# A change to a kernel

A Trainium2 kernel in Tile for eight cores. Each change is traced through the code before it is run; then its result is given, and at the end why.

## The inputs

From the reference program:

~~~python
kernel_name = 'mk_xattn_ffn_d2_seqx_r8_87a907'
~~~

The reference program's inputs, by name, type and shape, before any split over the cores:

~~~text
x: bfloat16 [16, 128, 128]
ctx_1024: bfloat16 [16, 128, 128]
L0_xattn_Wq: bfloat16 [128, 128]
L0_xattn_bq: bfloat16 [128]
L0_xattn_Wk: bfloat16 [128, 128]
L0_xattn_bk: bfloat16 [128]
L0_xattn_Wv: bfloat16 [128, 128]
L0_xattn_bv: bfloat16 [128]
L0_xattn_Wo: bfloat16 [128, 128]
L0_xattn_bo: bfloat16 [128]
L0_ffn_gate_w: bfloat16 [128, 8]
L0_ffn_gate_b: bfloat16 [8]
L0_ffn_w1: bfloat16 [8, 128, 512]
L0_ffn_b1: bfloat16 [8, 512]
L0_ffn_w2: bfloat16 [8, 512, 128]
L0_ffn_b2: bfloat16 [8, 128]
L0_ffn_ws1: bfloat16 [128, 512]
L0_ffn_bs1: bfloat16 [512]
L0_ffn_ws2: bfloat16 [512, 128]
L0_ffn_bs2: bfloat16 [128]
L1_xattn_Wq: bfloat16 [128, 1024]
L1_xattn_Wk: bfloat16 [128, 1024]
L1_xattn_Wv: bfloat16 [128, 1024]
L1_xattn_Wo: bfloat16 [1024, 128]
L1_xattn_bo: bfloat16 [128]
L1_ffn_Wg: bfloat16 [8, 128]
L1_ffn_W1: bfloat16 [8, 352, 128]
L1_ffn_W2: bfloat16 [8, 352, 128]
L1_ffn_W3: bfloat16 [8, 128, 352]
~~~

## The kernel

This version passes the check below. Lines that stand in the diff are not repeated here, as marked.

~~~python
from contextlib import ExitStack
from concourse import mybir
_B = ("core_a", "core_b", "hbm")
def input_shard_spec():
    return {
        "x": (_B, None, None),
        "ctx_1024": (_B, None, None),
        "L1_ffn_W1": (_B, None, None),
        "L1_ffn_W2": (_B, None, None),
        "L1_ffn_W3": (_B, None, None),
    }
def kernel(tc, ins, outs):
    nc = tc.nc
    dt = mybir.dt
    f32, f16, bf16 = dt.float32, dt.float16, dt.bfloat16
    AF = mybir.ActivationFunctionType
    ALU = mybir.AluOpType
    X, XY = mybir.AxisListType.X, mybir.AxisListType.XY
    PE, DVE, ACT, POOL, SP = nc.tensor, nc.vector, nc.scalar, nc.gpsimd, nc.sync
    with ExitStack() as es:
        cp = es.enter_context(tc.sbuf_pool(name="const", bufs=1))
        wp = es.enter_context(tc.sbuf_pool(name="work", bufs=2))
        pp = es.enter_context(tc.psum_pool(name="psum", bufs=1))
        def C(shape, d, name):
            return cp.tile(shape, d, name=name)
        def ps(name, b, d=f32):
            return pp.tile([128, 512 if d == f32 else 1024], d, name=name, tag=f"bank{b}", bufs=4)
        x_bf = C([128, 2, 128], bf16, "x_bf")
        ctx_bf = C([128, 2, 128], bf16, "ctx_bf")
        wq0 = C([128, 128], bf16, "wq0")
        wk0 = C([128, 128], bf16, "wk0")
        wv0 = C([128, 128], bf16, "wv0")
        wo0 = C([128, 128], bf16, "wo0")
        w1 = C([128, 9, 512], bf16, "w1")
        w2 = C([128, 9, 4, 128], bf16, "w2")
        wq1 = C([128, 1024], bf16, "wq1")
        wk1 = C([128, 1024], bf16, "wk1")
# ... lines 38 to 43 stand in the diff
        e3 = C([128, 352], bf16, "e3")
# ... lines 45 to 58 stand in the diff
        idh = C([128, 128], f16, "idh")
        nid = C([128, 128], bf16, "nid")
        sel = C([128, 16, 4, 8], bf16, "sel")
# ... lines 62 to 118 stand in the diff
            pw = ps("pwk", 1)
            PE.matmul(pw[:], lhsT=wk0[:], rhs=selv, start=True, stop=True)
            DVE.tensor_copy(wkT[:], pw[:])
            pc = ps("pc", 1, bf16)
# ... lines 123 to 182 stand in the diff
                    wta[:].rearrange("p e a f -> p e (a f)"),
                    wtm[:].rearrange("p a f -> p (a f)"),
                    remote_sem=recv,
# ... lines 186 to 215 stand in the diff
            DVE.bn_aggr(out=mv[:], in_=st[:])
            ve = W([128, 1], f32, name + "ve")
# ... lines 218 to 286 stand in the diff
                PE.matmul(po[:, k * 9 : k * 9 + 9], lhsT=pT[:, i, :], rhs=vaug[:, b, k, :], start=True, stop=True)
            po3 = po[:, 0:144].rearrange("p (s d) -> p s d", s=16)
            r = W([128, 16], f32, "a0r")
            DVE.reciprocal(r[:], po3[:, :, 8])
            o = W([128, 128], f32, "a0on")
            DVE.tensor_tensor(
                out=o[:].rearrange("p (g j d) -> p j g d", g=4, j=4),
                in0=po3[:, :, 0:8].rearrange("p (j g) d -> p j g d", j=4),
# ... lines 295 to 345 stand in the diff
                    ph[:].rearrange("p (c t) -> p c t", c=4),
                    lhsT=V[:],
                    rhs=idb[:, 32 + 4 * e : 36 + 4 * e].unsqueeze(2).to_broadcast([128, 4, 128]),
                    start=True,
                    stop=False,
                )
                for c in range(4):
                    PE.matmul(
                        ph[:, c * 128 : (c + 1) * 128], lhsT=w1[:, e, c * 128 : (c + 1) * 128], rhs=hTh[:], start=False, stop=c == 3
                    )
# ... lines 356 to 390 stand in the diff
                for i in range(4):
# ... lines 392 to 400 stand in the diff
                    for i in range(4):
                        n = half * 8 + r_ * 4 + i
                        assert slots[n] == (r_, half * 4 + i)
                        PE.matmul(
                            po[:, i * 65 : i * 65 + 65], lhsT=pT[:, n, :], rhs=v1[:, b, 2 * (half * 4 + i) + r_, :], start=True, stop=True
                        )
                    po3 = po[:, 0:260].rearrange("p (c d) -> p c d", c=4)
                    r = W([128, 4], f32, "a1r")
                    DVE.reciprocal(r[:], po3[:, :, 64])
# ... lines 410 to 496 stand in the diff
                cc.remote_dma_broadcast_einops(every[b][:], xo[b][:], remote_sem=cc.sems[b], repeat="R p f -> S p R f")
                cc.wait_inc(cc.sems[b], 16, acquire=[every[b][:]])
                SP.dma_start(out=ov[b], in_=every[b][:])
~~~

## The check

Each version is built for the chip and then run in the instruction-level simulator with its race detector on. The run must end, and the outputs must be finite and agree with the reference within bounds. A version can fail by a data race, a semaphore race, a deadlock, NaN or inf, wrong values, a read of memory that it has not written, or a refusal by the build. The simulator fills memory that was never written with NaN and refuses most reads of bytes that still belong to an earlier tile. Tile gives a tile its slot at its first write; tiles of one tag take their slots in the order in which the code first writes them, while other ready work may be reordered; a deadlock over slots is found when the kernel is built.

## Change 1, to the kernel above

~~~diff
--- before.py
+++ after.py
@@ -38,6 +38,7 @@
         wv1 = C([128, 1024], bf16, "wv1")
         wo1 = C([128, 8, 128], bf16, "wo1")
         gw = C([128, 8], bf16, "gw")
+        VA = C([128, 128], bf16, "VA")
         V = C([128, 128], bf16, "V")
         e1 = C([128, 3, 128], bf16, "e1")
         e2 = C([128, 3, 128], bf16, "e2")
@@ -45,14 +46,6 @@
         bqk = C([128, 2], bf16, "bqk")
         row = lambda k: ins[k][:].rearrange("(o d) -> o d", o=1)
         col = lambda k: ins[k][:].rearrange("(d o) -> d o", o=1)
-        SP.dma_start(out=x_bf[:], in_=ins["x"][:].rearrange("b t d -> t b d"))
-        ACT.dma_start(out=wq0[:], in_=ins["L0_xattn_Wq"][:])
-        SP.dma_start(out=ctx_bf[:], in_=ins["ctx_1024"][:].rearrange("b t d -> t b d"))
-        ACT.dma_start(out=wk0[:], in_=ins["L0_xattn_Wk"][:])
-        SP.dma_start(out=bqk[:, 0:1], in_=col("L0_xattn_bq"))
-        ACT.dma_start(out=bqk[:, 1:2], in_=col("L0_xattn_bk"))
-        SP.dma_start(out=wv0[:], in_=ins["L0_xattn_Wv"][:])
-        ACT.dma_start(out=wo0[:], in_=ins["L0_xattn_Wo"][:])
         ones = C([128, 128], f32, "ones")
         id32 = C([128, 128], f32, "id32")
         idb = C([128, 128], bf16, "idb")
@@ -62,57 +55,72 @@
         msk = C([128, 4], f32, "msk")
         nhalf = C([128, 1], f32, "nhalf")
         bpad = C([128, 512], bf16, "bpad")
-        POOL.memset(V[:], 0.0)
+        vaug = C([128, 2, 16, 9], f16, "vaug")
+        wtm = C([128, 3, 384], bf16, "wtm")
+        wta = C([128, 8, 3, 384], bf16, "wta")
+        v1 = C([128, 2, 16, 65], f16, "v1")
+        marr = [[C([128, 128], bf16, f"marr{i}{h}") for h in range(2)] for i in range(4)]
+        carr = [C([128, 128], f16, f"carr{i}") for i in range(2)]
+        selv = sel[:].rearrange("p a k d -> p (a k d)")
+        SP.dma_start(out=x_bf[:], in_=ins["x"][:].rearrange("b t d -> t b d"))
+        ACT.dma_start(out=wq0[:], in_=ins["L0_xattn_Wq"][:])
+        SP.dma_start(out=ctx_bf[:], in_=ins["ctx_1024"][:].rearrange("b t d -> t b d"))
+        ACT.dma_start(out=wk0[:], in_=ins["L0_xattn_Wk"][:])
         DVE.memset(ones[:], 1.0)
         DVE.memset(nhalf[:], -0.5)
+        DVE.memset(sel[:], 0.0)
         POOL.affine_select(
             out=id32[:], in_=ones[:], pattern=[[-1, 128]], compare_op=ALU.is_equal, fill=0.0, base=0, channel_multiplier=1
         )
-        DVE.memset(sel[:], 0.0)
         DVE.memset(bpad[:], 0.0)
-        DVE.tensor_copy(idb[:], id32[:])
-        DVE.tensor_copy(
-            sel[:, :, 0:3, :],
-            idb[:].rearrange("p (a d) -> p a d", d=8).unsqueeze(2).to_broadcast([128, 16, 3, 8]),
-        )
-        DVE.tensor_copy(idh[:], id32[:])
-        DVE.tensor_scalar(nid[:], id32[:], -1.0, None, op0=ALU.mult)
-        DVE.tensor_reduce(
-            out=msk[:], in_=id32[:].rearrange("p (j k d) -> p k j d", j=4, k=4), axis=XY, op=ALU.add, negate=True
-        )
-        selv = sel[:].rearrange("p a k d -> p (a k d)")
-        POOL.dma_start(out=V[2:3, :], in_=row("L0_xattn_bv"))
-        POOL.dma_start(out=V[3:4, :], in_=row("L0_xattn_bo"))
-        POOL.dma_start(out=V[6:7, 0:8], in_=row("L0_ffn_gate_b"))
-        POOL.dma_start(out=V[32:64, :], in_=ins["L0_ffn_b1"][:].rearrange("e (c p) -> (e c) p", c=4))
-        POOL.dma_start(out=V[64:68, :], in_=ins["L0_ffn_bs1"][:].rearrange("(c p) -> c p", c=4))
-        POOL.dma_start(out=V[4:5, :], in_=row("L0_ffn_bs2"))
-        POOL.dma_start(out=V[8:16, :], in_=ins["L0_ffn_b2"][:])
-        POOL.dma_start(out=V[5:6, :], in_=row("L1_xattn_bo"))
-        POOL.dma_start(out=V[16:24, :], in_=ins["L1_ffn_Wg"][:])
-        SP.dma_start(out=gw[:], in_=ins["L0_ffn_gate_w"][:])
+        DVE.memset(VA[:], 0.0)
+        POOL.memset(V[:], 0.0)
+        SP.dma_start(out=bqk[:, 0:1], in_=col("L0_xattn_bq"))
+        SP.dma_start(out=bqk[:, 1:2], in_=col("L0_xattn_bk"))
+        SP.dma_start(out=wv0[:], in_=ins["L0_xattn_Wv"][:])
+        SP.dma_start(out=wo0[:], in_=ins["L0_xattn_Wo"][:])
+        SP.dma_start(out=VA[2:3, :], in_=row("L0_xattn_bv"))
+        SP.dma_start(out=VA[3:4, :], in_=row("L0_xattn_bo"))
+        SP.dma_start(out=wk1[:], in_=ins["L1_xattn_Wk"][:])
+        SP.dma_start(out=wv1[:], in_=ins["L1_xattn_Wv"][:])
         SP.dma_start(out=e1[:, 0:2, :], in_=ins["L1_ffn_W1"][0, 0:256, :].rearrange("(c p) d -> p c d", c=2))
         SP.dma_start(out=e1[0:96, 2, :], in_=ins["L1_ffn_W1"][0, 256:352, :])
         SP.dma_start(out=e2[:, 0:2, :], in_=ins["L1_ffn_W2"][0, 0:256, :].rearrange("(c p) d -> p c d", c=2))
         SP.dma_start(out=e2[0:96, 2, :], in_=ins["L1_ffn_W2"][0, 256:352, :])
         SP.dma_start(out=e3[:], in_=ins["L1_ffn_W3"][0])
+        SP.dma_start(out=w1[:, 8, :], in_=ins["L0_ffn_ws1"][:])
+        SP.dma_start(out=w2[:, 8], in_=ins["L0_ffn_ws2"][:].rearrange("(c p) d -> p c d", c=4))
         for e0, e1_ in ((0, 2), (2, 5), (5, 8)):
             SP.dma_start(out=w1[:, e0:e1_, :], in_=ins["L0_ffn_w1"][e0:e1_].rearrange("e d h -> d e h"))
             SP.dma_start(out=w2[:, e0:e1_], in_=ins["L0_ffn_w2"][e0:e1_].rearrange("e (c p) d -> p e c d", c=4))
-        SP.dma_start(out=w1[:, 8, :], in_=ins["L0_ffn_ws1"][:])
-        SP.dma_start(out=w2[:, 8], in_=ins["L0_ffn_ws2"][:].rearrange("(c p) d -> p c d", c=4))
-        SP.dma_start(out=wk1[:], in_=ins["L1_xattn_Wk"][:])
-        SP.dma_start(out=wv1[:], in_=ins["L1_xattn_Wv"][:])
         SP.dma_start(out=wq1[:], in_=ins["L1_xattn_Wq"][:])
         SP.dma_start(out=wo1[:], in_=ins["L1_xattn_Wo"][:].rearrange("(c p) d -> p c d", c=8))
         def rowsel(i, n):
             return idb[:, i : i + 1].to_broadcast([128, n])
-        wqT = C([128, 512], f32, "wqT")
+        wqT = C([128, 512], bf16, "wqT")
         wkT = C([128, 512], bf16, "wkT")
         wvT = C([128, 128], bf16, "wvT")
         woT = C([128, 128], f32, "woT")
         ctxT = C([128, 2, 128], bf16, "ctxT")
-        def prep():
+        kaug = C([128, 4, 256], f16, "kaug")
+        khi = C([128, 4, 256], f16, "khi")
+        wg = C([128, 8], f32, "wg")
+        gwf = C([128, 8], f32, "gwf")
+        k1 = C([128, 2, 8, 128], f16, "k1")
+        warm = C([128, 1], f32, "warm")
+        def consts():
+            ACT.activation(warm[:], nhalf[:], AF.Exp)
+            DVE.tensor_copy(idb[:], id32[:])
+            DVE.tensor_copy(
+                sel[:, :, 0:3, :],
+                idb[:].rearrange("p (a d) -> p a d", d=8).unsqueeze(2).to_broadcast([128, 16, 3, 8]),
+            )
+            DVE.tensor_reduce(
+                out=msk[:], in_=id32[:].rearrange("p (j k d) -> p k j d", j=4, k=4), axis=XY, op=ALU.add, negate=True
+            )
+            DVE.tensor_copy(idh[:], id32[:])
+            DVE.tensor_scalar(nid[:], id32[:], -1.0, None, op0=ALU.mult)
+        def prep_q():
             pw = ps("pwq", 0)
             PE.matmul(pw[:], lhsT=wq0[:], rhs=selv, start=True, stop=True)
             ACT.copy(wqT[:], pw[:])
@@ -123,60 +131,67 @@
             for b in range(2):
                 PE.transpose(pc[:, b * 128 : (b + 1) * 128], ctx_bf[:, b, :], idb[:])
             DVE.tensor_copy(ctxT[:], pc[:, 0:256].rearrange("p (b t) -> p b t", b=2))
+        def prep_b():
             pb = ps("pb", 0)
             PE.matmul(pb[0:2, :], lhsT=bqk[:], rhs=selv, start=True, stop=True)
-            DVE.tensor_copy(bpad[0:2, :], pb[0:2, :])
+            ACT.copy(bpad[0:2, :], pb[0:2, :])
+        def pool_late():
+            for m in marr[0] + marr[1]:
+                POOL.memset(m[:], 0.0)
+            POOL.memset(vaug[:], 1.0)
+            POOL.dma_start(out=gw[:], in_=ins["L0_ffn_gate_w"][:])
+            POOL.dma_start(out=V[6:7, 0:8], in_=row("L0_ffn_gate_b"))
+            POOL.dma_start(out=V[32:64, :], in_=ins["L0_ffn_b1"][:].rearrange("e (c p) -> (e c) p", c=4))
+            POOL.dma_start(out=V[64:68, :], in_=ins["L0_ffn_bs1"][:].rearrange("(c p) -> c p", c=4))
+            POOL.dma_start(out=V[4:5, :], in_=row("L0_ffn_bs2"))
+            POOL.dma_start(out=V[8:16, :], in_=ins["L0_ffn_b2"][:])
+            POOL.dma_start(out=V[5:6, :], in_=row("L1_xattn_bo"))
+            POOL.dma_start(out=V[16:24, :], in_=ins["L1_ffn_Wg"][:])
+            POOL.memset(v1[:], 1.0)
+            POOL.memset(wtm[:], 0.0)
+            for m in carr:
+                POOL.memset(m[:], 0.0)
+                POOL.memset(m[:, 4:5], 1.0)
+        def k0(gg):
+            pk = ps("pk", gg)
+            for k in range(2):
+                g = 2 * gg + k
+                o = pk[:, k * 256 : (k + 1) * 256]
+                PE.matmul(o, lhsT=wkT[:, g * 128 : (g + 1) * 128], rhs=ctxT[:].rearrange("p b t -> p (b t)"), start=True, stop=False)
+                PE.matmul(o, lhsT=bpad[:, g * 128 : (g + 1) * 128], rhs=rowsel(1, 256), start=False, stop=True)
+            pk3 = pk[:].rearrange("p (g t) -> p g t", g=2)
+            sl = slice(2 * gg, 2 * gg + 2)
+            ACT.copy(khi[:, sl, :], pk3)
+            DVE.scalar_tensor_tensor(out=kaug[:, sl, :], in0=khi[:, sl, :], scalar=msk[:, 2:3], in1=pk3, op0=ALU.mult, op1=ALU.add)
+        def wvo():
             pw2 = ps("pw2", 1)
             PE.matmul(pw2[:, 0:128], lhsT=wv0[:], rhs=idb[:], start=True, stop=True)
             PE.matmul(pw2[:, 128:256], lhsT=wo0[:], rhs=idb[:], start=True, stop=True)
             ACT.copy(wvT[:], pw2[:, 0:128])
             ACT.copy(woT[:], pw2[:, 128:256])
-        kaug = C([128, 4, 256], f16, "kaug")
-        khi = C([128, 4, 256], f16, "khi")
-        vaug = C([128, 2, 16, 9], f16, "vaug")
-        POOL.memset(vaug[:], 1.0)
-        def kv0():
-            for gg in range(2):
-                pk = ps("pk", gg)
-                for k in range(2):
-                    g = 2 * gg + k
-                    o = pk[:, k * 256 : (k + 1) * 256]
-                    PE.matmul(o, lhsT=wkT[:, g * 128 : (g + 1) * 128], rhs=ctxT[:].rearrange("p b t -> p (b t)"), start=True, stop=False)
-                    PE.matmul(o, lhsT=bpad[:, g * 128 : (g + 1) * 128], rhs=rowsel(1, 256), start=False, stop=True)
-                pk3 = pk[:].rearrange("p (g t) -> p g t", g=2)
-                sl = slice(2 * gg, 2 * gg + 2)
-                ACT.copy(khi[:, sl, :], pk3)
-                DVE.scalar_tensor_tensor(out=kaug[:, sl, :], in0=khi[:, sl, :], scalar=msk[:, 2:3], in1=pk3, op0=ALU.mult, op1=ALU.add)
+        def v0():
             for b in range(2):
                 pv0 = ps("pv0", b)
                 PE.matmul(pv0[:, 0:128], lhsT=ctxT[:, b, :], rhs=wvT[:], start=True, stop=False)
-                PE.matmul(pv0[:, 0:128], lhsT=rowsel(2, 128), rhs=V[:], start=False, stop=True)
+                PE.matmul(pv0[:, 0:128], lhsT=rowsel(2, 128), rhs=VA[:], start=False, stop=True)
                 ACT.copy(
                     vaug[:, b].rearrange("p (j g) d -> p j g d", j=4)[:, :, :, 0:8],
                     pv0[:, 0:128].rearrange("p (g j d) -> p j g d", g=4, j=4),
                 )
-        wg = C([128, 8], f32, "wg")
-        gwf = C([128, 8], f32, "gwf")
-        wtm = C([128, 3, 384], bf16, "wtm")
-        wta = C([128, 8, 3, 384], bf16, "wta")
-        POOL.memset(wtm[:], 0.0)
-        def experts():
-            pv = ps("pv", 0, bf16)
-            PE.transpose(pv[:, 0:128], V[:], idb[:])
-            DVE.tensor_copy(wg[:], pv[:, 16:24])
-            DVE.tensor_copy(gwf[:], gw[:])
+        def experts(b):
             for a, e in enumerate((e1, e2)):
-                pt = ps("pte", a, bf16)
+                pt = ps("pte", b, bf16)
                 for c in range(3):
                     n = 128 if c < 2 else 96
                     PE.transpose(pt[:, c * 128 : c * 128 + n], e[0:n, c, :], idb[0:n, 0:n])
                 ACT.copy(wtm[:, a, 0:352], pt[:, 0:352])
-            pt = ps("pte", 0, bf16)
+            pt = ps("pte", b, bf16)
             for c in range(3):
                 n = 128 if c < 2 else 96
                 PE.transpose(pt[0:n, c * 128 : (c + 1) * 128], e3[:, c * 128 : c * 128 + n], idb[:])
             ACT.copy(wtm[:, 2, 0:256], pt[:, 0:256])
             ACT.copy(wtm[0:96, 2, 256:384], pt[0:96, 256:384])
+        def share():
             with tc.collective(replica_groups=[list(range(8))], shared_outs=[wta[:]], sems=1) as cc:
                 (recv,) = cc.sems
                 cc.remote_dma_broadcast_einops(
@@ -186,30 +201,23 @@
                     repeat="R p f -> S p R f",
                 )
                 cc.wait_inc(recv, 16, acquire=[wta[:]])
-        k1 = C([128, 2, 8, 128], f16, "k1")
-        v1 = C([128, 2, 16, 65], f16, "v1")
-        POOL.memset(v1[:], 1.0)
-        def kv1():
-            for b in range(2):
-                for hf in range(2):
-                    p = ps("pk1", b)
-                    for i in range(4):
-                        c = hf * 4 + i
-                        PE.matmul(p[:, i * 128 : (i + 1) * 128], lhsT=wk1[:, c * 128 : (c + 1) * 128], rhs=ctxT[:, b, :], start=True, stop=True)
-                    ACT.copy(k1[:, b, hf * 4 : hf * 4 + 4], p[:].rearrange("p (c t) -> p c t", c=4))
-                    p = ps("pv1", b)
-                    PE.matmul(p[:], lhsT=ctxT[:, b, :], rhs=wv1[:, hf * 512 : (hf + 1) * 512], start=True, stop=True)
-                    ACT.copy(v1[:, b, hf * 8 : hf * 8 + 8, 0:64], p[:].rearrange("p (h d) -> p h d", h=8))
-        marr = [C([128, 128], bf16, f"marr{i}") for i in range(4)]
-        for m in marr:
-            POOL.memset(m[:], 0.0)
-        carr = [C([128, 128], f16, f"carr{i}") for i in range(2)]
-        for m in carr:
-            POOL.memset(m[:], 0.0)
-            POOL.memset(m[:, 4:5], 1.0)
+        def wgs():
+            pv = ps("pv", 0, bf16)
+            PE.transpose(pv[:, 0:128], V[:], idb[:])
+            DVE.tensor_copy(wg[:], pv[:, 16:24])
+            DVE.tensor_copy(gwf[:], gw[:])
+        def kv1(b, hf):
+            p = ps("pk1", b)
+            for i in range(4):
+                c = hf * 4 + i
+                PE.matmul(p[:, i * 128 : (i + 1) * 128], lhsT=wk1[:, c * 128 : (c + 1) * 128], rhs=ctxT[:, b, :], start=True, stop=True)
+            ACT.copy(k1[:, b, hf * 4 : hf * 4 + 4], p[:].rearrange("p (c t) -> p c t", c=4))
+            p = ps("pv1", b)
+            PE.matmul(p[:], lhsT=ctxT[:, b, :], rhs=wv1[:, hf * 512 : (hf + 1) * 512], start=True, stop=True)
+            ACT.copy(v1[:, b, hf * 8 : hf * 8 + 8, 0:64], p[:].rearrange("p (h d) -> p h d", h=8))
         def W(shape, d, name):
             return wp.tile(shape, d, name=name)
-        def layernorm(xin, d, name):
+        def ln_stats(xin, name):
             st = W([128, 6], f32, name + "st")
             DVE.bn_stats(out=st[:], in_=xin)
             mv = W([128, 2], f32, name + "mv")
@@ -218,69 +226,92 @@
             POOL.tensor_scalar(ve[:], mv[:, 1:2], 1e-5, None, op0=ALU.add)
             rs = W([128, 1], f32, name + "rs")
             POOL.tensor_tensor(out=rs[:], in0=ve[:], in1=nhalf[:], op=ALU.pow)
+            return mv, rs
+        def ln_apply(xin, mv, rs, d, name):
             h = W([128, 128], d, name + "h")
             DVE.tensor_scalar(h[:], xin, mv[:, 0:1], rs[:, 0:1], op0=ALU.subtract, op1=ALU.mult)
             return h
-        def attn_weights(name, qa, ka, b, layer, m, scale):
+        def attn_weights(name, qa, ka, b, layer, ms, scale, res):
             rows = 32 if layer == 0 else 64
             pT = W([128, 16, 128], f16, name + "pT")
             if layer == 0:
                 bk = [(j, [(g, 36 * j + g) for g in range(4)]) for j in range(4)]
             else:
                 bk = [(n % 2, [(c, 64 * (n % 2) + c) for c in range(4 * (n // 2), 4 * (n // 2) + 4)]) for n in range(4)]
-            for n0 in range(0, 4, 2):
+            def smax(h):
                 ss = [ps(name + "s", b) for _ in range(2)]
                 for i in range(4):
                     for n in range(2):
-                        t, hs = bk[n0 + n]
+                        t, hs = bk[2 * h + n]
                         sl = slice(t * rows, (t + 1) * rows)
                         PE.matmul(ss[n][:, i * 128 : (i + 1) * 128], lhsT=qa[sl, hs[i][0], :], rhs=ka(sl, hs[i][0]), start=True, stop=True)
                 for n in range(2):
-                    mc = bk[n0 + n][1][0][1]
+                    mc = bk[2 * h + n][1][0][1]
                     DVE.tensor_reduce(
-                        out=m[:, mc : mc + 4], in_=ss[n][:].rearrange("p (g t) -> p g t", g=4), axis=X, op=ALU.max
+                        out=ms[h][:, mc : mc + 4], in_=ss[n][:].rearrange("p (g t) -> p g t", g=4), axis=X, op=ALU.max
                     )
-            pm = ps(name + "pm", b, bf16)
-            PE.transpose(pm[:, 0:128], m[:], idb[:])
-            mT = W([128, 128], bf16, name + "mT")
-            ACT.copy(mT[:], pm[:, 0:128])
-            slots = []
-            for n0 in range(0, 4, 2):
+            def sexp(h):
+                pm = ps(name + "pm", b, bf16)
+                PE.transpose(pm[:, 0:128], ms[h][:], idb[:])
+                mT = W([128, 128], bf16, name + "mT")
+                ACT.copy(mT[:], pm[:, 0:128])
                 ss = [ps(name + "st", b) for _ in range(2)]
                 for i in range(4):
                     for n in range(2):
-                        t, hs = bk[n0 + n]
+                        t, hs = bk[2 * h + n]
+                        sl = slice(t * rows, (t + 1) * rows)
+                        PE.matmul(ss[n][:, i * 128 : (i + 1) * 128], lhsT=ka(sl, hs[i][0]), rhs=qa[sl, hs[i][0], :], start=True, stop=False)
                         g, mc = hs[i]
-                        sl = slice(t * rows, (t + 1) * rows)
-                        o = ss[n][:, i * 128 : (i + 1) * 128]
-                        PE.matmul(o, lhsT=ka(sl, g), rhs=qa[sl, g, :], start=True, stop=False)
-                        PE.matmul(o, lhsT=nid[sl, mc : mc + 1].to_broadcast([rows, 128]), rhs=mT[sl, :], start=False, stop=True)
+                        PE.matmul(
+                            ss[n][:, i * 128 : (i + 1) * 128],
+                            lhsT=nid[sl, mc : mc + 1].to_broadcast([rows, 128]),
+                            rhs=mT[sl, :],
+                            start=False,
+                            stop=True,
+                        )
                 for n in range(2):
-                    ACT.activation(
-                        pT[:, 4 * (n0 + n) : 4 * (n0 + n) + 4, :], ss[n][:].rearrange("p (h t) -> p h t", h=4), AF.Exp, scale=scale
-                    )
-                    slots += [(bk[n0 + n][0], g) for g, _ in bk[n0 + n][1]]
-            return pT, slots
-        xs = [None, None]
-        def attn0(b):
-            h = layernorm(x_bf[:, b, :], f32, "a0")
+                    k = 4 * (2 * h + n)
+                    ACT.activation(pT[:, k : k + 4, :], ss[n][:].rearrange("p (h t) -> p h t", h=4), AF.Exp, scale=scale)
+            smax(0)
+            yield name + "max0"
+            smax(1)
+            yield name + "max1"
+            sexp(0)
+            yield name + "exp0"
+            sexp(1)
+            yield name + "exp1"
+            res["pT"] = pT
+            res["slots"] = [(t, g) for t, hs in bk for g, _ in hs]
+        def attn0(b, st):
+            mv, rs = ln_stats(x_bf[:, b, :], "a0")
+            yield "a0ln"
+            h = ln_apply(x_bf[:, b, :], mv, rs, f32, "a0")
+            yield "a0h"
             p = ps("a0t", b)
             PE.transpose(p[:, 0:128], h[:], id32[:])
-            hT = W([128, 128], f32, "a0hT")
-            ACT.copy(hT[:], p[:, 0:128])
+            hhi = W([128, 128], bf16, "a0hhi")
+            ACT.copy(hhi[:], p[:, 0:128])
+            hlo = W([128, 128], bf16, "a0hlo")
+            DVE.tensor_tensor(out=hlo[:], in0=p[:, 0:128], in1=hhi[:], op=ALU.subtract)
+            yield "a0t"
             pq = ps("a0q", b)
             for g in range(4):
                 o = pq[:, g * 128 : (g + 1) * 128]
-                PE.matmul(o, lhsT=wqT[:, g * 128 : (g + 1) * 128], rhs=hT[:], start=True, stop=False)
+                w = wqT[:, g * 128 : (g + 1) * 128]
+                PE.matmul(o, lhsT=w, rhs=hhi[:], start=True, stop=False)
+                PE.matmul(o, lhsT=w, rhs=hlo[:], start=False, stop=False)
                 PE.matmul(o, lhsT=bpad[:, g * 128 : (g + 1) * 128], rhs=rowsel(0, 128), start=False, stop=True)
             pq3 = pq[:].rearrange("p (g t) -> p g t", g=4)
             qhi = W([128, 4, 128], f16, "a0qhi")
             ACT.copy(qhi[:], pq3)
             qa = W([128, 4, 128], f16, "a0qa")
             DVE.scalar_tensor_tensor(out=qa[:], in0=qhi[:], scalar=msk[:, 1:2], in1=pq3, op0=ALU.mult, op1=ALU.add)
-            pT, slots = attn_weights(
-                "a0", qa, lambda sl, g: kaug[sl, g, b * 128 : (b + 1) * 128], b, 0, marr[b], 1.0 / 8.0**0.5
+            yield "a0q"
+            res = {}
+            yield from attn_weights(
+                "a0", qa, lambda sl, g: kaug[sl, g, b * 128 : (b + 1) * 128], b, 0, marr[b], 1.0 / 8.0**0.5, res
             )
+            pT, slots = res["pT"], res["slots"]
             po = ps("a0o", b)
             for i, (j, g) in enumerate(slots):
                 k = 4 * j + g
@@ -295,51 +326,31 @@
                 in1=r[:].rearrange("p (j g) -> p j g", j=4).unsqueeze(3).to_broadcast([128, 4, 4, 8]),
                 op=ALU.mult,
             )
+            yield "a0o"
             p = ps("a0ot", b)
             PE.transpose(p[:, 0:128], o[:], id32[:])
             oT = W([128, 128], f32, "a0oT")
             ACT.copy(oT[:], p[:, 0:128])
             p = ps("a0y", b)
-            PE.matmul(p[:, 0:128], lhsT=oT[:], rhs=woT[:], start=True, stop=False)
-            PE.matmul(p[:, 0:128], lhsT=rowsel(3, 128), rhs=V[:], start=False, stop=True)
+            PE.matmul(p[:, 0:128], lhsT=rowsel(3, 128), rhs=VA[:], start=True, stop=False)
+            yield "a0ot"
+            PE.matmul(p[:, 0:128], lhsT=oT[:], rhs=woT[:], start=False, stop=True)
             xn = W([128, 128], f32, "x1")
             DVE.tensor_tensor(out=xn[:], in0=p[:, 0:128], in1=x_bf[:, b, :], op=ALU.add)
-            xs[b] = xn
-        def ffn0(b):
-            x1 = xs[b]
-            h = layernorm(x1[:], f32, "f0")
+            st["x"] = xn
+            st["ln"] = ln_stats(xn[:], "f0")
+            yield "x1"
+        def ffn0(b, st):
+            x1 = st["x"]
+            h = ln_apply(x1[:], *st["ln"], f32, "f0")
             p = ps("f0t", b)
             PE.transpose(p[:, 0:128], h[:], id32[:])
             hTh = W([128, 128], f16, "f0hTh")
             ACT.copy(hTh[:], p[:, 0:128])
             hT = W([128, 128], f32, "f0hT")
             DVE.tensor_copy(hT[:], p[:, 0:128])
-            pg = ps("f0g", b)
-            PE.matmul(pg[:, 0:8], lhsT=hT[:], rhs=gwf[:], start=True, stop=False)
-            PE.matmul(pg[:, 0:8], lhsT=rowsel(6, 128), rhs=V[:, 0:8], start=False, stop=True)
-            lg = W([128, 8], f32, "f0lg")
-            DVE.tensor_copy(lg[:], pg[:, 0:8])
-            m8 = W([128, 8], f32, "f0m8")
-            DVE.max(m8[:], lg[:])
-            dd = W([128, 1], f32, "f0d")
-            POOL.tensor_tensor(out=dd[:], in0=m8[:, 0:1], in1=m8[:, 1:2], op=ALU.subtract)
-            th = W([128, 1], f32, "f0th")
-            ACT.activation(th[:], dd[:], AF.Tanh, scale=0.5)
-            u = W([128, 1], f32, "f0u")
-            POOL.tensor_scalar(u[:], th[:], -0.5, 0.5, op0=ALU.mult, op1=ALU.add)
-            ca = W([128, 8], f32, "f0ca")
-            POOL.tensor_scalar(ca[:], lg[:], m8[:, 1:2], u[:, 0:1], op0=ALU.is_ge, op1=ALU.mult)
-            cb = W([128, 8], f32, "f0cb")
-            POOL.tensor_scalar(cb[:], lg[:], m8[:, 0:1], th[:, 0:1], op0=ALU.is_ge, op1=ALU.mult)
-            comb = W([128, 8], f32, "f0comb")
-            POOL.tensor_tensor(out=comb[:], in0=ca[:], in1=cb[:], op=ALU.add)
-            POOL.tensor_copy(carr[b][:, 8:16], comb[:])
-            pc = ps("f0ct", b, f16)
-            PE.transpose(pc[:, 0:128], carr[b][:], idh[:])
-            cT = W([128, 128], f16, "f0cT")
-            DVE.tensor_copy(cT[:], pc[:, 0:128])
+            yield "f0t"
             acc = ps("f0acc", b)
-            PE.matmul(acc[:, 0:128], lhsT=cT[:], rhs=V[:], start=True, stop=False)
             def hidden(e):
                 ph = ps("f0h", b)
                 PE.matmul(
@@ -356,35 +367,97 @@
                 a = wp.tile([128, 4, 128], f16, name="f0a", bufs=4)
                 ACT.activation(a[:], ph[:].rearrange("p (c t) -> p c t", c=4), AF.Gelu)
                 return a
-            for q in range(2):
-                py = ps("f0y", b)
+            g = {}
+            def gate1():
+                pg = ps("f0y", b)
+                PE.matmul(pg[:, 0:8], lhsT=hT[:], rhs=gwf[:], start=True, stop=False)
+                PE.matmul(pg[:, 0:8], lhsT=rowsel(6, 128), rhs=V[:, 0:8], start=False, stop=True)
+                lg = W([128, 8], f32, "f0lg")
+                DVE.tensor_copy(lg[:], pg[:, 0:8])
+                m8 = W([128, 8], f32, "f0m8")
+                DVE.max(m8[:], lg[:])
+                dd = W([128, 1], f32, "f0d")
+                POOL.tensor_tensor(out=dd[:], in0=m8[:, 0:1], in1=m8[:, 1:2], op=ALU.subtract)
+                g["lg"], g["m8"], g["dd"] = lg, m8, dd
+            def gate2():
+                lg, m8, dd = g["lg"], g["m8"], g["dd"]
+                th = W([128, 1], f32, "f0th")
+                ACT.activation(th[:], dd[:], AF.Tanh, scale=0.5)
+                u = W([128, 1], f32, "f0u")
+                POOL.tensor_scalar(u[:], th[:], -0.5, 0.5, op0=ALU.mult, op1=ALU.add)
+                ca = W([128, 8], f32, "f0ca")
+                POOL.tensor_scalar(ca[:], lg[:], m8[:, 1:2], u[:, 0:1], op0=ALU.is_ge, op1=ALU.mult)
+                cb = W([128, 8], f32, "f0cb")
+                POOL.tensor_scalar(cb[:], lg[:], m8[:, 0:1], th[:, 0:1], op0=ALU.is_ge, op1=ALU.mult)
+                comb = W([128, 8], f32, "f0comb")
+                POOL.tensor_tensor(out=comb[:], in0=ca[:], in1=cb[:], op=ALU.add)
+                POOL.tensor_copy(carr[b][:, 8:16], comb[:])
+                g["comb"] = comb
+            def gate3():
+                pc = ps("f0y", b, f16)
+                PE.transpose(pc[:, 0:128], carr[b][:], idh[:])
+                cT = W([128, 128], f16, "f0cT")
+                DVE.tensor_copy(cT[:], pc[:, 0:128])
+                g["cT"] = cT
+            order = [8] + list(range(8))
+            py = None
+            prev = None
+            zs = []
+            def second(e, a):
+                nonlocal py
+                if e == 8:
+                    for c in range(4):
+                        PE.matmul(acc[:, 0:128], lhsT=a[:, c, :], rhs=w2[:, 8, c, :], start=c == 0, stop=False)
+                    return
+                k = e % 4
+                if k == 0:
+                    py = ps("f0y", b)
+                for c in range(4):
+                    PE.matmul(py[:, k * 128 : (k + 1) * 128], lhsT=a[:, c, :], rhs=w2[:, e, c, :], start=c == 0, stop=c == 3)
+                if k == 3:
+                    z = W([128, 4, 128], f16, "f0z")
+                    DVE.tensor_tensor(
+                        out=z[:],
+                        in0=py[:].rearrange("p (e d) -> p e d", e=4),
+                        in1=g["comb"][:, e - 3 : e + 1].unsqueeze(2).to_broadcast([128, 4, 128]),
+                        op=ALU.mult,
+                    )
+                    zs.append(z)
+            def addz(last):
+                z = zs.pop()
                 for k in range(4):
-                    e = 4 * q + k
-                    a = hidden(e)
-                    for c in range(4):
-                        PE.matmul(py[:, k * 128 : (k + 1) * 128], lhsT=a[:, c, :], rhs=w2[:, e, c, :], start=c == 0, stop=c == 3)
-                z = W([128, 4, 128], f16, "f0z")
-                DVE.tensor_tensor(
-                    out=z[:],
-                    in0=py[:].rearrange("p (e d) -> p e d", e=4),
-                    in1=comb[:, 4 * q : 4 * q + 4].unsqueeze(2).to_broadcast([128, 4, 128]),
-                    op=ALU.mult,
-                )
-                for k in range(4):
-                    PE.matmul(acc[:, 0:128], lhsT=idh[:], rhs=z[:, k, :], start=False, stop=False)
-            a = hidden(8)
-            for c in range(4):
-                PE.matmul(acc[:, 0:128], lhsT=a[:, c, :], rhs=w2[:, 8, c, :], start=False, stop=c == 3)
+                    PE.matmul(acc[:, 0:128], lhsT=idh[:], rhs=z[:, k, :], start=False, stop=last and k == 3)
+            for i, e in enumerate(order):
+                a = hidden(e)
+                if i == 1:
+                    gate1()
+                if i == 2:
+                    gate2()
+                if prev is not None:
+                    second(*prev)
+                    if i == 3:
+                        gate3()
+                    if i == 6:
+                        PE.matmul(acc[:, 0:128], lhsT=g["cT"][:], rhs=V[:], start=False, stop=False)
+                        addz(False)
+                prev = (e, a)
+                yield f"f0e{i}"
+            second(*prev)
+            yield "f0y"
+            addz(True)
             x2 = W([128, 128], f32, "x2")
             DVE.tensor_tensor(out=x2[:], in0=acc[:, 0:128], in1=x1[:], op=ALU.add)
-            xs[b] = x2
-        def attn1(b):
-            x2 = xs[b]
-            h = layernorm(x2[:], f16, "a1")
+            st["x"] = x2
+            st["ln"] = ln_stats(x2[:], "a1")
+            yield "x2"
+        def attn1(b, st):
+            x2 = st["x"]
+            h = ln_apply(x2[:], *st["ln"], f16, "a1")
             p = ps("a1t", b, f16)
             PE.transpose(p[:, 0:128], h[:], idh[:])
             hT = W([128, 128], f16, "a1hT")
             DVE.tensor_copy(hT[:], p[:, 0:128])
+            yield "a1t"
             q = W([128, 8, 128], f16, "a1qa")
             for hf in range(2):
                 pq = ps("a1q", b)
@@ -392,9 +465,13 @@
                     c = hf * 4 + i
                     PE.matmul(pq[:, i * 128 : (i + 1) * 128], lhsT=wq1[:, c * 128 : (c + 1) * 128], rhs=hT[:], start=True, stop=True)
                 ACT.copy(q[:, hf * 4 : hf * 4 + 4, :], pq[:].rearrange("p (c t) -> p c t", c=4))
-            pT, slots = attn_weights("a1", q, lambda sl, g: k1[sl, b, g, :], b, 1, marr[2 + b], 0.125)
+            yield "a1q"
+            res = {}
+            yield from attn_weights("a1", q, lambda sl, g: k1[sl, b, g, :], b, 1, marr[2 + b], 0.125, res)
+            pT, slots = res["pT"], res["slots"]
             oT = W([128, 8, 128], f16, "a1oT")
-            for half in range(2):
+            os_ = []
+            def pv(half):
                 o = W([128, 4, 2, 64], f16, "a1on")
                 for r_ in range(2):
                     po = ps("a1o", b)
@@ -410,87 +487,153 @@
                     DVE.tensor_tensor(
                         out=o[:, :, r_, :], in0=po3[:, :, 0:64], in1=r[:].unsqueeze(2).to_broadcast([128, 4, 64]), op=ALU.mult
                     )
+                os_.append(o)
+            def ot(half):
+                o = os_[half]
                 pt_ = ps("a1ot", b, f16)
                 for c in range(4):
                     PE.transpose(pt_[:, c * 128 : (c + 1) * 128], o[:, c].rearrange("p r d -> p (r d)"), idh[:])
                 ACT.copy(oT[:, half * 4 : half * 4 + 4, :], pt_[:, 0:512].rearrange("p (c t) -> p c t", c=4))
+            pv(0)
+            yield "a1pv0"
+            pv(1)
+            ot(0)
+            yield "a1pv1"
             py = ps("a1y", b)
             PE.matmul(py[:, 0:128], lhsT=rowsel(5, 128), rhs=V[:], start=True, stop=False)
-            for c in range(8):
+            for c in range(4):
+                PE.matmul(py[:, 0:128], lhsT=oT[:, c, :], rhs=wo1[:, c, :], start=False, stop=False)
+            ot(1)
+            yield "a1y"
+            for c in range(4, 8):
                 PE.matmul(py[:, 0:128], lhsT=oT[:, c, :], rhs=wo1[:, c, :], start=False, stop=c == 7)
             x3 = W([128, 128], f32, "x3")
             DVE.tensor_tensor(out=x3[:], in0=py[:, 0:128], in1=x2[:], op=ALU.add)
-            xs[b] = x3
+            st["x"] = x3
+            st["ln"] = ln_stats(x3[:], "f1")
+            yield "x3"
         every = [C([128, 8, 128], bf16, f"every{b}") for b in range(2)]
         xo = [C([128, 128], bf16, f"xo{b}") for b in range(2)]
-        def ffn1(b):
-            x3 = xs[b]
-            h = layernorm(x3[:], f32, "f1")
+        def ffn1(b, st):
+            x3 = st["x"]
+            h = ln_apply(x3[:], *st["ln"], f32, "f1")
             p = ps("f1t", b)
             PE.transpose(p[:, 0:128], h[:], id32[:])
             hTh = W([128, 128], f16, "f1hTh")
             ACT.copy(hTh[:], p[:, 0:128])
             hT = W([128, 128], f32, "f1hT")
             DVE.tensor_copy(hT[:], p[:, 0:128])
-            pg = ps("f1g", b)
-            PE.matmul(pg[:, 0:8], lhsT=hT[:], rhs=wg[:], start=True, stop=True)
-            sc = W([128, 8], f32, "f1sc")
-            DVE.tensor_copy(sc[:], pg[:, 0:8])
-            m8 = W([128, 8], f32, "f1m8")
-            DVE.max(m8[:], sc[:])
+            yield "f1t"
             w = W([128, 8], f32, "f1w")
-            DVE.scalar_tensor_tensor(out=w[:], in0=sc[:], scalar=m8[:, 1:2], in1=sc[:], op0=ALU.is_ge, op1=ALU.mult)
-            acc = ps("f1acc", b)
-            for q in range(2):
-                for k in range(4):
-                    e = 4 * q + k
-                    pa = ps("f1ga", b)
-                    pu = ps("f1up", b)
-                    for mi, pp_ in ((0, pa), (1, pu)):
-                        for c in range(3):
-                            PE.matmul(
-                                pp_[:, c * 128 : (c + 1) * 128],
-                                lhsT=wta[:, e, mi, c * 128 : (c + 1) * 128],
-                                rhs=hTh[:],
-                                start=True,
-                                stop=True,
-                            )
-                    sg = wp.tile([128, 384], bf16, name="f1sg", bufs=4)
-                    ACT.activation(sg[:], pa[:, 0:384], AF.Silu)
-                    a = wp.tile([128, 384], bf16, name="f1a", bufs=4)
-                    DVE.tensor_tensor(out=a[:], in0=pu[:, 0:384], in1=sg[:], op=ALU.mult)
-                    if k == 0:
-                        py = ps("f1y", b)
+            def gate():
+                pg = ps("f1g", b)
+                PE.matmul(pg[:, 0:8], lhsT=hT[:], rhs=wg[:], start=True, stop=True)
+                sc = W([128, 8], f32, "f1sc")
+                DVE.tensor_copy(sc[:], pg[:, 0:8])
+                m8 = W([128, 8], f32, "f1m8")
+                DVE.max(m8[:], sc[:])
+                DVE.scalar_tensor_tensor(out=w[:], in0=sc[:], scalar=m8[:, 1:2], in1=sc[:], op0=ALU.is_ge, op1=ALU.mult)
+            def first(e):
+                pa = ps("f1ga", b)
+                pu = ps("f1up", b)
+                for mi, pp_ in ((0, pa), (1, pu)):
                     for c in range(3):
                         PE.matmul(
-                            py[:, k * 128 : (k + 1) * 128],
-                            lhsT=a[:, c * 128 : (c + 1) * 128],
-                            rhs=wta[:, e, 2, c * 128 : (c + 1) * 128],
-                            start=c == 0,
-                            stop=c == 2,
+                            pp_[:, c * 128 : (c + 1) * 128],
+                            lhsT=wta[:, e, mi, c * 128 : (c + 1) * 128],
+                            rhs=hTh[:],
+                            start=True,
+                            stop=True,
                         )
-                z = W([128, 4, 128], bf16, "f1z")
-                DVE.tensor_tensor(
-                    out=z[:],
-                    in0=py[:].rearrange("p (e d) -> p e d", e=4),
-                    in1=w[:, 4 * q : 4 * q + 4].unsqueeze(2).to_broadcast([128, 4, 128]),
-                    op=ALU.mult,
-                )
+                sg = wp.tile([128, 384], bf16, name="f1sg", bufs=4)
+                ACT.activation(sg[:], pa[:, 0:384], AF.Silu)
+                a = wp.tile([128, 384], bf16, name="f1a", bufs=4)
+                DVE.tensor_tensor(out=a[:], in0=pu[:, 0:384], in1=sg[:], op=ALU.mult)
+                return a
+            acc = None
+            py = None
+            zs = []
+            def second(e, a):
+                nonlocal py
+                k = e % 4
+                if k == 0:
+                    py = ps("f1y", b)
+                for c in range(3):
+                    PE.matmul(
+                        py[:, k * 128 : (k + 1) * 128],
+                        lhsT=a[:, c * 128 : (c + 1) * 128],
+                        rhs=wta[:, e, 2, c * 128 : (c + 1) * 128],
+                        start=c == 0,
+                        stop=c == 2,
+                    )
+                if k == 3:
+                    z = W([128, 4, 128], bf16, "f1z")
+                    DVE.tensor_tensor(
+                        out=z[:],
+                        in0=py[:].rearrange("p (e d) -> p e d", e=4),
+                        in1=w[:, e - 3 : e + 1].unsqueeze(2).to_broadcast([128, 4, 128]),
+                        op=ALU.mult,
+                    )
+                    zs.append(z)
+            def addz(q):
+                z = zs.pop()
                 for k in range(4):
                     PE.matmul(acc[:, 0:128], lhsT=idb[:], rhs=z[:, k, :], start=q == 0 and k == 0, stop=q == 1 and k == 3)
+            prev = None
+            for e in range(8):
+                a = first(e)
+                if e == 0:
+                    gate()
+                if prev is not None:
+                    second(*prev)
+                    if e == 5:
+                        acc = ps("f1acc", b)
+                        addz(0)
+                prev = (e, a)
+                yield f"f1e{e}"
+            second(*prev)
+            yield "f1y"
+            addz(1)
             DVE.tensor_tensor(out=xo[b][:], in0=acc[:, 0:128], in1=x3[:], op=ALU.add)
-        prep()
-        kv0()
-        attn0(0)
-        attn0(1)
-        experts()
-        ffn0(0)
-        kv1()
-        ffn0(1)
-        attn1(0)
-        attn1(1)
-        ffn1(0)
-        ffn1(1)
+            yield "xo"
+        def stream(b):
+            st = {}
+            yield from attn0(b, st)
+            yield from ffn0(b, st)
+            yield from attn1(b, st)
+            yield from ffn1(b, st)
+        def late_pool():
+            for m in marr[2] + marr[3]:
+                POOL.memset(m[:], 0.0)
+        after = {
+            (1, "a0ln"): [prep_q, pool_late],
+            (1, "a0h"): [prep_b, lambda: k0(0), lambda: k0(1)],
+            (1, "a0q"): [wvo],
+            (0, "a0max1"): [lambda: kv1(0, 0), v0],
+            (1, "a0max1"): [lambda: kv1(1, 0), lambda: kv1(1, 1), late_pool],
+            (1, "a0exp1"): [wgs],
+            (1, "a0o"): [lambda: experts(1), share],
+            (1, "a0ot"): [lambda: kv1(0, 1)],
+        }
+        with tc.manual_schedule(engines={mybir.EngineType.PE, mybir.EngineType.Activation, mybir.EngineType.DVE, mybir.EngineType.Pool}):
+            consts()
+            gens = [stream(0), stream(1)]
+            LAG = 1
+            alive = [True, True]
+            i = 0
+            while any(alive):
+                for b in range(2):
+                    if not alive[b] or (b == 1 and i < LAG):
+                        continue
+                    try:
+                        lab = next(gens[b])
+                    except StopIteration:
+                        alive[b] = False
+                        continue
+                    for f in after.pop((b, lab), []):
+                        f()
+                i += 1
+            assert not after, after
         ov = outs[0][:].rearrange("(r b) t d -> b t r d", b=2)
         with tc.collective(replica_groups=[list(range(8))], shared_outs=[every[0][:], every[1][:]], sems=2) as cc:
             for b in range(2):
~~~

### Trace

1. Hunks in order.
 (a) New const tile `VA` [128,128] bf16.
 (b) The early DMAs move below the tile declarations.
 (c) `vaug`, `wtm`, `wta`, `v1`, `marr`, `carr` are declared early, and `marr` becomes 4x2 tiles. bv/bo go to `VA`, and the other rows of `V` are loaded in `pool_late`. `wqT` becomes bf16. The constants move into `consts()`.
 (d) `prep`, `kv0`, `experts` and `kv1` are split into `prep_q`, `prep_b`, `k0`, `wvo`, `v0`, `experts`, `share`, `wgs`, `kv1(b,hf)`.
 (e) `layernorm` splits in two. `attn_weights`, `attn0`, `ffn0`, `attn1` and `ffn1` become generators. `a0hT` f32 becomes `hhi`/`hlo` bf16.
 (f) The driver interleaves two streams with `LAG = 1` under `tc.manual_schedule` for PE, ACT, DVE and Pool.

2. Driver timing. Labels of a stream: a0ln 0, a0h 1, a0t 2, a0q 3, a0max0 4, a0max1 5, a0exp0 6, a0exp1 7, a0o 8, a0ot 9, x1 10, f0t 11, f0e0..f0e8 12-20, and so on. Stream 0 does index i at trip i; stream 1 does index i-1, after it. The hooks therefore land so: i=1 `prep_q`, `pool_late`; i=2 `prep_b`, `k0`; i=4 `wvo`; i=5 (after stream 0) `kv1(0,0)`, `v0`; i=6 `kv1(1,*)`, `late_pool`; i=8 `wgs`; i=9 `experts`, `share`; i=10 `kv1(0,1)`. Every key is a label that is really yielded, so `assert not after` holds.

3. Is any tile read before it is written in this order? Stream 0 at a0q (i=3) reads `wqT` (i=1) and `bpad` (i=2). At a0max0 (i=4) it reads `kaug` (i=2) and writes `marr[0]`, zeroed at i=1. At a0o (i=8) it reads `vaug`, ones at i=1 and filled at i=5 from `wvT` of i=4. The `woT` of i=4 is read at x1. `gwf` (i=8) is read by gate1 at f0e1 (i=13). `k1`/`v1` are complete at i=10, well before attn1. `marr[2..3]` are zeroed at i=6. `wtm` is zeroed in `pool_late` before `experts`. Every writer precedes its reader.

4. Contents of `V` and `VA`. `rowsel(2)` and `rowsel(3)` now take `rhs=VA[:]`, whose rows 2 and 3 hold bv and bo; `DVE.memset(VA[:], 0.0)` covers the rest. Remaining users of `V` take rows 4, 5, 6, 8-15, 32-67 and, through the transpose, 16-23; each has its DMA in `pool_late`, after the memset of `V`. No 0 x NaN product arises.

5. Does the bf16 `wqT` lose anything? `wq0` is bf16 and `selv` is one-hot, so each product is a single bf16 value and the cast is exact. h becomes `hhi` plus the residue `hlo`, about 16 bits together, and both are multiplied by `w`. The flags are start=True, False, False with stop on bpad, so the group is well formed. `hlo` has one PSUM input and one SBUF input, which is within the one-PSUM-input rule that the Trainium skill gives in "PSUM — Partial Sum Buffer". ACT reads that bank before DVE, since `hlo` needs `hhi`.

6. Split max tiles. For layer 0, h=0 has j=0,1 with columns 36j..36j+3; h=1 has j=2,3. `nid[sl, mc]` takes row mc of `mT`, and mc=36j+g lies in 32j..32j+31. For layer 1, h=0 uses columns 0-3 and 64-67, and h=1 uses 4-7 and 68-71. Each `ms[h]` is zero elsewhere, so the transpose is defined. Slot index k=4*(2h+n) gives 0,4,8,12; `slots[n] == (r_, half*4+i)` at n=8 gives bk[2] = (0,4), as asserted.

7. Could the fixed order deadlock over PSUM? Each tag has 4 slots, given from a free set. A cycle needs an allocation before the last access of the tiles holding all four.
 ffn0: at i=1 of its loop, ph(0), pg, acc. At 2: acc, py, ph(1). At 3: acc, py, ph(2), pc, with ph(1) already consumed by its Gelu. At 6: acc, new py, ph(5), the old py having been read by z at 5. Four at most.
 ffn1: e=5 has pa, pu, py, then acc, which makes four. At e=6 `first(6)` needs two slots; those of pa5/pu5 are read by Silu and the product earlier in order. py and acc stay, so four again.
 The hooks use short tiles: `kv1(0,1)` in bank0 meets stream 0 at x1, whose a0y tile is already read. `experts(1)` meets stream 1 at a0o, whose po is read. `kv1(0,1)` also falls while stream 1 holds its a0y tile, but that is in bank1.

8. SBUF tags with two slots shared by both streams. The tight one is `a1on`: stream 0 pv(0) takes A; stream 1 is at exp1. Stream 0 pv(1) takes B, and ot(0) frees A. Stream 1 pv(0) takes A's slot. Stream 0 ot(1) frees B before yielding a1y. Stream 1 pv(1) then takes B's slot. It never exceeds two. `f0z`: stream 0 allocates at f0e5 and consumes at f0e6, while stream 1 allocates at that same trip, later in order. `f0a` with 4 slots peaks at three. `f0comb`, `f0cT`, mv, rs, x1, x2 and x3 are one per stream.

9. Accumulation in `f0acc`: second(8) opens with start on c==0, then `cT` and four idh products at i=6, then `addz(True)` with stop at k==3. z of e=3 is appended at loop 5 and popped at 6; z of e=7 is popped at the end. `g["comb"]` exists from loop 2 and is sliced e-3:e+1, that is 0:4 and 4:8. ffn1: `addz(0)` starts at e=5, `addz(1)` stops. The a0y group stays open over a yield, but alone in its bank, so no other first matmul clears its bits.

10. Row tiles: in smax and sexp, ss[0] and ss[1] are separate tiles and each keeps one t, so different row tiles never share a bank while their tiles are live, which is the exception the Trainium skill names for TensorE writes.

11. `share()` inside the manual order: `wtm` is complete before the broadcast, and `wait_inc(recv, 16, acquire=[wta[:]])` precedes every `wta` read in code order. All eight cores run the same order, so a blocked queue on one core waits for sends and ready signals that each core issues before its own wait. How the builder places a collective in that block is not visible. The final collective lies outside it.

12. Space: `VA` and the extra `marr` add about 1.25 KiB; `wqT` gives back 1 KiB, and `hhi`/`hlo` replace `a0hT` at equal size. Growth is tiny. `wp.tile` names are otherwise the former ones.

13. Weighing: no fault follows from the printed lines. The riskiest new access is the `a1on` reuse under interleaving, closed by `ot(1)` standing before `yield "a1y"`. The residual risk is the collective within the manual block. The forecast is a pass.

Verdict before the run: it passes the check (chance of passing: 83 in 100).

### Result

The version passed the check.

## Why change 1 passed

A near version read memory that it had not written, or went out of bounds:

~~~text
concourse.bass_interp.WorkerFailure: Worker process crashed during simulation: 1 (exit code 1), 2 (exit code 1), 3 (exit code 1), 4 (exit code 1), 5 (exit code 1), 6 (exit code 1), 7 (exit code 1), 8 (exit code 1)
Worker 1 raised RuntimeError: Attempt to read data for sbuf tensor kaug_184 (id: 53) accessed memory that's uninitialized
(The other workers' errors are in this exception's `raised`, and on stderr.)
~~~

From that version to this one:

~~~diff
--- before.py
+++ after.py
@@ -607,17 +607,13 @@
                 POOL.memset(m[:], 0.0)
         after = {
-            (0, "a0ln"): [lambda: None],
             (1, "a0ln"): [prep_q, pool_late],
-            (1, "a0h"): [prep_b],
-            (0, "a0q"): [lambda: k0(0)],
-            (1, "a0q"): [lambda: k0(1), wvo],
+            (1, "a0h"): [prep_b, lambda: k0(0), lambda: k0(1)],
+            (1, "a0q"): [wvo],
             (0, "a0max1"): [lambda: kv1(0, 0), v0],
             (1, "a0max1"): [lambda: kv1(1, 0), lambda: kv1(1, 1), late_pool],
             (1, "a0exp1"): [wgs],
-            (0, "f0e8"): [],
             (1, "a0o"): [lambda: experts(1), share],
             (1, "a0ot"): [lambda: kv1(0, 1)],
         }
-        after = {k: list(v) for k, v in after.items()}
         with tc.manual_schedule(engines={mybir.EngineType.PE, mybir.EngineType.Activation, mybir.EngineType.DVE, mybir.EngineType.Pool}):
             consts()
~~~

The place that the near version broke is the order of writing and reading `kaug`. `smax(0)` of stream 0 takes `for g in range(4)`, so its scores read all four g of `kaug`, before it yields `a0max0`. Stream 0 does that on trip i=4, before stream 1 moves in the same trip.

What keeps it right is `(1, "a0h"): [prep_b, lambda: k0(0), lambda: k0(1)]`. With `LAG = 1`, stream 1 reaches `a0h` on i=2. There `sl = slice(2 * gg, 2 * gg + 2)` has `k0(0)` write g 0 and 1, and `k0(1)` write g 2 and 3. Their own sources, `wkT`, `ctxT`, `msk`, `idb` and `bpad`, come from `prep_q`, `consts`, `prep_b` and the memset of `bpad`, all earlier in the order.

The near version put `k0(0)` at `(0, "a0q")`, i=3, and `k0(1)` at `(1, "a0q")`. That is i=4, but after stream 0's `smax(0)`. So g 2 and 3 were read unwritten. The message names the tensor, `kaug_184`, as "uninitialized"; that the reader was this matmul is likely, since it names no instruction.

The rule is in the code and the message: in this hand-ordered schedule a read must follow its writer in the driver's order. The dropped `lambda: None`, empty list and copy of `after` are inert.

On a chip. No chip run of this version is shown, and a pass in the simulator leaves that open.

The trace in hindsight. The forecast was right. Step 3 decided it, on step 2's trip numbers: "At a0max0 (i=4) it reads `kaug` (i=2)". Recounted, that holds, as do the hook trips, the four-slot PSUM counts of step 7, the `a1on` order of step 8 and the 1.25 KiB of step 12.

Step 11 misplaces the wait if "its own wait" means the `wait_inc`: by default that call executes nothing and holds no engine. This core's later accesses of `wta` wait for the 16; that each core's send stands before them in the order still holds. That step also left the collective's place in the manual block as a doubt; the pass settles that it builds and runs there. Step 13 called `a1on` the riskiest access; the near run shows that `kaug` was the place that broke.

To carry over. When streams are interleaved by hand and setup work is hung on their labels, number the trips and check that every slice a stage reads is written by a hook that runs before that stage, counting the order of the streams within one trip.
